# A change to a kernel

A Trainium2 kernel in raw Bass. Each change is traced through the code before it is run; then its result is given, and at the end why.

## The inputs

From the reference program:

~~~python
kernel_name = 'mk_conv_seq_d2_conv_nhwc192_r4_908793'
~~~

The reference program's inputs, by name, type and shape:

~~~text
x: float32 [32, 56, 56, 48]
L0_conv_W1: float32 [16, 48]
L0_conv_b1: float32 [16]
L0_conv_W2: float32 [16, 16]
L0_conv_b2: float32 [16]
L0_conv_mask_token: float32 [8, 16]
L0_conv_Wh: float32 [2304, 16]
L0_conv_bh: float32 [2304]
L0_conv_Wd: float32 [16, 48]
L0_conv_bd: float32 [16]
L0_conv_Wu: float32 [48, 16]
L0_conv_bu: float32 [48]
L1_conv_ln1_g: float32 [48]
L1_conv_ln1_b: float32 [48]
L1_conv_w_qkv: float32 [48, 144]
L1_conv_b_qkv: float32 [144]
L1_conv_bias_table: float32 [169, 6]
L1_conv_w_proj: float32 [48, 48]
L1_conv_b_proj: float32 [48]
L1_conv_ln2_g: float32 [48]
L1_conv_ln2_b: float32 [48]
L1_conv_w_ffn1: float32 [3, 3, 48, 192]
L1_conv_bn1_scale: float32 [192]
L1_conv_bn1_shift: float32 [192]
L1_conv_w_ffn2: float32 [1, 1, 192, 48]
L1_conv_bn2_scale: float32 [48]
L1_conv_bn2_shift: float32 [48]
~~~

## The kernel

This version passes the check below. Parts that the changes do not touch are left out, as marked.

~~~python
from contextlib import ExitStack
import numpy as np
import concourse.bass as bass
from concourse import mybir
F32 = mybir.dt.float32
F32R = mybir.dt.float32r
ALU = mybir.AluOpType
ACT = mybir.ActivationFunctionType
AX = mybir.AxisListType
B, H, W, C = 32, 56, 56, 48
D, M = 16, 8
WS, SHIFT, HEADS = 7, 3, 6
HD = C // HEADS
HID = 4 * C
N = WS * WS
NWC = W // WS
HW = H * W
# ... lines 18 to 21 left out
PAIRS = GI // 2
GROUPS = B // GI
P1 = 2 * C
R1 = 8
T1 = R1 * W
C1 = H // R1
STORES = 3
BO = 64
PP = BO + C
T2 = WS * W
RC = H // WS
CHUNKS = RC * B // 2
OP = BO + C + HEADS
HN = HEADS * N
DUOS = NWC // 2
YW = W + 2
TY = WS * YW
XP = W + SHIFT
# ... lines 40 to 53 left out
PACK1 = Pack({
# ... lines 55 to 57 left out
    "same_image": (GI * M, 128), "same_k": (128, 128), "image": (128, GI), "ci": (128, 2 * D),
    "spread_ci": (D, 128),
})
PACK2 = Pack({
    "wq": (PP, PP), "wk": (PP, PP), "wv": (PP, 2 * C), "wvd": (PP, PP), "wp": (PP, PP),
    "g1": (PP, 1), "be1": (PP, 1), "bq": (PP, 1), "bk": (PP, 1), "bv": (PP, 1), "bp": (PP, 1),
    "g2": (PP, 1), "be2": (PP, 1), "rel": (2 * N, HN), "masked": (2 * N, 4 * N),
# ... lines 65 to 72 left out
def layer0(nc, x, pack, x1s):
    ctx = ExitStack()
    with ctx:
        def sb(name, shape, dtype=F32):
            return ctx.enter_context(nc.sbuf_tensor(name, shape, dtype))
        def sem(name):
            return ctx.enter_context(nc.semaphore(name))
# ... lines 80 to 85 left out
        down_hi = sb("down_hi", [128, H + 2, W + 2], F32R)
        down_lo = sb("down_lo", [128, H + 2, W + 2], F32R)
# ... lines 88 to 101 left out
        ps = [ctx.enter_context(nc.psum_tensor(f"pa{i}", [128, 512], F32)) for i in range(8)]
        weights_in = sem("l0_weights_in")
        x_in = [sem(f"l0_x_in{k}") for k in range(2)]
        x_out = [sem(f"l0_x_out{k}") for k in range(2)]
        pad_zero = sem("l0_pad_zero")
        in_mm, w2_done, mt_done = sem("in_mm"), sem("w2_done"), sem("mt_done")
        wu_hi_set, wu_set, down_hi_set, down_split = sem("wu_hi_set"), sem("wu_set"), sem("down_hi_set"), sem("down_split")
        conv_hi_set, conv_split = sem("conv_hi_set"), sem("conv_split")
        relu_done, down_done, feat_done, logit_done = sem("relu_done"), sem("down_done"), sem("feat_done"), sem("logit_done")
        lmax_done, nmax_done, exp_done, rsum_done, msel_done = (
            sem("lmax_done"), sem("nmax_done"), sem("l0_exp_done"), sem("rsum_done"), sem("msel_done"))
        msum_done, part_done, mwf_done, mdiag_done = sem("msum_done"), sem("part_done"), sem("mwf_done"), sem("mdiag_done")
        rep_done, mrep_done, cw_done = sem("rep_done"), sem("mrep_done"), sem("cw_done")
        cw_hi_set, cw_lo_set, cwt_hi_set, cwt_set = sem("cw_hi_set"), sem("cw_lo_set"), sem("cwt_hi_set"), sem("cwt_set")
        conv_done, gelu_done, up_done, x1_done = sem("conv_done"), sem("gelu_done"), sem("up_done"), sem("x1_done")
# ... lines 117 to 120 left out
        def cols(c):
            return slice(c * T1, (c + 1) * T1)
        block = ctx.enter_context(nc.Block())
        @block.sync
        def _(sp):
            sp.dma_start(cw[:, :], pack).then_inc(weights_in, 16)
            def load(k, g):
                for p in range(PAIRS):
                    sp.dma_start(xt[k][:, p, :], x[bass.ds((g * PAIRS + p) * P1, P1), :]).then_inc(x_in[k], 16)
            def store(k, g):
                whole = (RC - 1) * T2
                start, wrap = SHIFT * W, SHIFT * W
                for p in range(PAIRS):
                    pair = g * PAIRS + p
                    sp.dma_start(x1s[0:RC - 1, pair, :, :].rearrange("n c t -> c n t"),
                                 xt[k][:, p, start:start + whole].rearrange("c (n t) -> c n t", n=RC - 1)).then_inc(x_out[k], 16)
                    sp.dma_start(x1s[RC - 1, pair, :, 0:T2 - wrap], xt[k][:, p, start + whole:HW]).then_inc(x_out[k], 16)
                    sp.dma_start(x1s[RC - 1, pair, :, T2 - wrap:T2], xt[k][:, p, 0:wrap]).then_inc(x_out[k], 16)
            for k in range(2):
                load(k, k)
            for g in range(GROUPS):
                k = g % 2
                sp.wait_ge(x1_done, (g + 1) * C1 * PAIRS + 1)
                store(k, g)
                if g + 2 < GROUPS:
                    sp.wait_ge(x_out[k], (g // 2 + 1) * PAIRS * STORES * 16)
                    load(k, g + 2)
            for k in range(2):
                sp.wait_ge(x_out[k], GROUPS // 2 * PAIRS * STORES * 16)
        @block.gpsimd
        def _(pool):
# ... lines 152 to 154 left out
            with pool.Fori(0, GROUPS) as g:
                for c in range(C1):
                    inner = (slice(None), slice(1 + c * R1, 1 + (c + 1) * R1), slice(1, 1 + W))
                    pool.wait_ge(down_hi_set, g * C1 + c + 1)
                    pool.tensor_tensor(down_lo[inner], mid[:, c % 2, :].rearrange("q (r n) -> q r n", r=R1), down_hi[inner],
                                       ALU.subtract).then_inc(down_split, 1)
                for c in range(C1):
                    pool.wait_ge(conv_hi_set, g * C1 + c + 1)
                    pool.tensor_tensor(conv_lo[:, c % 2, :], mid[:, c % 2, :], conv_hi[:, c % 2, :],
                                       ALU.subtract).then_inc(conv_split, 1)
        @block.tensor
        def _(pe):
            pe.wait_ge(weights_in, 16)
            pe.wait_ge(wu_set, 1)
            with pe.Fori(0, GROUPS // 2) as gg:
                for k in range(2):
# ... lines 171 to 210 left out
                    for c in range(C1 + 1):
                        if c < C1:
                            if c >= 2:
                                pe.wait_ge(gelu_done, g * C1 + c - 1)
                            for i, (weights, image) in enumerate(((cwt_hi, down_hi), (cwt_hi, down_lo), (cwt_lo, down_hi))):
                                if c == 0 and i == 2:
                                    pe.wait_ge(cwt_set, g + 1)
                                for t in range(TAPS):
                                    mm = pe.matmul(ps[c % 2][:, 0:T1], weights[:, t, :, :].rearrange("q i c -> q (i c)"),
                                                   image[:, c * R1 + t // 3:c * R1 + t // 3 + R1, t % 3:t % 3 + W],
                                                   start=i == 0 and t == 0, stop=i == 2 and t == TAPS - 1)
                            mm.then_inc(conv_done, 1)
                        if c >= 1:
                            pe.wait_ge(conv_split, g * C1 + c)
                            for p in range(PAIRS):
                                if c >= 2:
                                    pe.wait_ge(x1_done, (g * C1 + c - 2) * PAIRS + p + 2)
                                rows = slice(p * P1, (p + 1) * P1)
                                for i, (weights, image) in enumerate(((wu_hi, conv_hi), (wu_lo, conv_hi), (wu_hi, conv_lo))):
                                    mm = pe.matmul(ps[2 + p][0:P1, 0:T1], weights[:, rows], image[:, (c - 1) % 2, :],
# ... lines 231 to 233 left out
        def _(act):
            act.wait_ge(weights_in, 16)
            act.wait_ge(pad_zero, 1)
            with act.Fori(0, GROUPS // 2) as gg:
                for k in range(2):
                    g = gg * 2 + k
                    for c in range(C1):
                        if c >= 2:
                            act.wait_ge(down_split, g * C1 + c - 1)
                        for q in range(2):
                            act.wait_ge(in_mm, (g * C1 + c) * 2 + q + 1)
                            for i in range(2):
                                rows = slice(64 * q + 32 * i, 64 * q + 32 * i + 32)
                                ins = act.activation(mid[rows, c % 2, :], ps[2 * (c % 2) + q][64 * i + 32:64 * i + 64, 0:T1],
                                                     ACT.Gelu_apprx_sigmoid, bias=w("bd")[rows, :])
                            ins.then_inc(down_done, 1)
                        act.wait_ge(down_done, (g * C1 + c) * 2 + 2)
                        act.activation(down_hi[:, 1 + c * R1:1 + (c + 1) * R1, 1:1 + W],
                                       mid[:, c % 2, :].rearrange("q (r n) -> q r n", r=R1), ACT.Copy).then_inc(down_hi_set, 1)
# ... lines 253 to 263 left out
        def _(dve):
            dve.engine_nop().then_inc(x1_done, 1)
            dve.wait_ge(weights_in, 16)
            dve.tensor_copy(wu_hi[:, :], w("wu")).then_inc(wu_hi_set, 1)
            dve.wait_ge(wu_hi_set, 1)
            dve.tensor_tensor(wu_lo[:, :], w("wu"), wu_hi[:, :], ALU.subtract).then_inc(wu_set, 1)
            with dve.Fori(0, GROUPS // 2) as gg:
                for k in range(2):
                    g = gg * 2 + k
                    for c in range(C1 + 2):
                        if c < C1:
                            if c >= 2:
                                dve.wait_ge(w2_done, g * C1 + c - 1)
                            for q in range(2):
                                dve.wait_ge(down_done, (g * C1 + c) * 2 + q + 1)
                                for i in range(2):
                                    rows = slice(64 * q + 32 * i, 64 * q + 32 * i + 32)
                                    ins = dve.tensor_scalar(hidden[rows, c % 2, :], ps[2 * (c % 2) + q][64 * i:64 * i + 32, 0:T1],
                                                            w("b1")[rows, :], 0.0, op0=ALU.add, op1=ALU.max)
                                ins.then_inc(relu_done, 1)
# ... lines 284 to 308 left out
                    dve.tensor_scalar(mdiag[:, :], w("image"), mwf[:, 0:1], None, op0=ALU.mult).then_inc(mdiag_done, 1)
# ... lines 310 to 318 left out
                    dve.tensor_tensor(cw_lo[:, :, :], conv_weights, cw_hi[:, :, :], ALU.subtract).then_inc(cw_lo_set, 1)
                    image = w("image")
                    for i in range(GI):
                        ins = dve.tensor_scalar(cwt_hi[:, :, i, :], cw_hi[:, :, :], image[:, i:i + 1], None, op0=ALU.mult)
                    ins.then_inc(cwt_hi_set, 1)
                    dve.wait_ge(cw_lo_set, g + 1)
                    for i in range(GI):
                        ins = dve.tensor_scalar(cwt_lo[:, :, i, :], cw_lo[:, :, :], image[:, i:i + 1], None, op0=ALU.mult)
                    ins.then_inc(cwt_set, 1)
# ... lines 328 to 333 left out
def attention(nc, x1s, pack, x2s, ys):
    ctx = ExitStack()
    with ctx:
        def sb(name, shape):
            return ctx.enter_context(nc.sbuf_tensor(name, shape, F32))
        def sem(name):
            return ctx.enter_context(nc.semaphore(name))
        cw = sb("cw2", [128, PACK2.width])
        wqs, wks, wvs = sb("wqs", [PP, PP]), sb("wks", [PP, PP]), sb("wvs", [PP, 2 * C])
        bqs, bks, bvs, bps = sb("bqs", [PP, 1]), sb("bks", [PP, 1]), sb("bvs", [PP, 1]), sb("bps", [PP, 1])
        bias = sb("bias", [2 * N, 2, 2, HN])
        xin = [sb(f"xin{a}", [PP, WS, XP]) for a in range(2)]
        xres = [sb(f"xres{a}", [PP, WS, W]) for a in range(2)]
        xc = sb("xc", [PP, T2])
        sq = sb("sq", [PP, T2])
        lnv = sb("lnv", [PP, T2])
        rstd = sb("rstd", [PP, T2])
        h = sb("h", [PP, NWC, 2, N])
        ks = sb("ks", [PP, NWC, N])
        qbd = [sb(f"qbd{a}", [PP, NWC, 2 * N]) for a in range(2)]
        kex = [sb(f"kex{a}", [PP, NWC, HEADS, N]) for a in range(2)]
        vex = [sb(f"vex{a}", [2 * N, NWC, HEADS // 2, 2 * BO]) for a in range(2)]
        s_sb = [sb(f"s{i}", [2 * N, 2, HN]) for i in range(2)]
        mx = [sb(f"mx{i}", [2 * N, 2, HEADS]) for i in range(2)]
        pt = [sb(f"pt{i}", [2 * N, 2 * HN + OP - 2 * N]) for i in range(2)]
        osb = [sb(f"osb{a}", [OP, WS, W]) for a in range(2)]
        lnd = sb("lnd", [PP, T2])
        rden = sb("rden", [PP, T2])
        odiv = sb("odiv", [PP, T2])
        xo = [sb(f"xo{a}", [PP, WS, W]) for a in range(2)]
        xc2, sq2, lnv2, rstd2 = sb("xc2", [PP, T2]), sb("sq2", [PP, T2]), sb("lnv2", [PP, T2]), sb("rstd2", [PP, T2])
        y = [sb(f"y{a}", [PP, WS, YW]) for a in range(2)]
        ps_s = [ctx.enter_context(nc.psum_tensor(f"ps_s{i}", [128, 512], F32)) for i in range(3)]
# ... lines 367 to 373 stand in the diff
        x2_out = [sem(f"x2_out{a}") for a in range(2)]
        y_out = [sem(f"y_out{a}") for a in range(2)]
        wrapped, xres_set = sem("wrapped"), sem("xres_set")
        center_mm, xc_copied, squared, var_mm, ln_done, rstd_done, h_done, h_twice = (
            sem("center_mm"), sem("xc_copied"), sem("squared"), sem("var_mm"), sem("ln_done"), sem("rstd_done"), sem("h_done"),
            sem("h_twice"))
        q_mm, q_set, k_mm, k_set, v_mm, v_set, kex_set = (
            sem("q_mm"), sem("q_set"), sem("k_mm"), sem("k_set"), sem("v_mm"), sem("v_set"), sem("kex_set"))
        o_set, den_mm, lnd_done, rden_set, odiv_set, proj_mm, x2_set = (
            sem("o_set"), sem("den_mm"), sem("lnd_done"), sem("rden_set"), sem("odiv_set"), sem("proj_mm"), sem("x2_set"))
        center2_mm, xc2_copied, squared2, var2_mm, ln2_done, rstd2_done, ymul_done, y_set = (
            sem("center2_mm"), sem("xc2_copied"), sem("squared2"), sem("var2_mm"), sem("ln2_done"), sem("rstd2_done"),
            sem("ymul_done"), sem("y_set"))
        s_mm, s_biased, max_done, shifted, exp_done, t_mm, pt_set, pv_mm = (
            sem("s_mm"), sem("s_biased"), sem("max_done"), sem("shifted"), sem("exp_done"), sem("t_mm"), sem("pt_set"), sem("pv_mm"))
        def w(name):
            return PACK2.at(cw, name)
        pairs = B // 2
        def each_chunk(body):
            split = (RC - 1) * pairs // 2
            last = CHUNKS // 2 - 1
            body(0, 0, 0, 0)
            body(1, 0, 1, 0)
            for low, start, end in ((0, 1, split), (1, split, last)):
                with body.engine.Fori(start, end) as m:
                    body(m * 2, m, 0, low)
                    body(m * 2 + 1, m, 1, low)
            body(CHUNKS - 2, last, 0, 1)
            body(CHUNKS - 1, last, 1, 1)
        def at_edges(n):
            if isinstance(n, int):
                return n >= 2, n >= 1, n + 1 < CHUNKS, n + 2 < CHUNKS
            return True, True, True, True
        def windows(ap):
            return ap.rearrange("c (r w k) -> c w r k", r=WS, w=NWC)
        block = ctx.enter_context(nc.Block())
        @block.sync
        def _(sp):
            sp.dma_start(cw[:, :], pack).then_inc(weights_in, 16)
            def load(n, a):
                for i in range(2):
                    sp.dma_start(xin[a][BO * i:BO * i + C, :, 0:W],
                                 x1s[n, C * i:C * i + C, :].rearrange("c (r n) -> c r n", r=WS)).then_inc(x_in[a], 16)
            def store(n, a):
                sp.wait_ge(x2_set, n + 1)
                sp.wait_ge(y_set, n + 1)
                for i in range(2):
                    sp.dma_start(x2s[n, C * i:C * i + C, :].rearrange("c (r n) -> c r n", r=WS),
                                 xo[a][BO * i:BO * i + C, :, :]).then_inc(x2_out[a], 16)
                    sp.dma_start(ys[n, C * i:C * i + C, :].rearrange("c (r n) -> c r n", r=WS),
                                 y[a][BO * i:BO * i + C, :, :]).then_inc(y_out[a], 16)
            def load_ahead(n, a):
# ... lines 426 to 432 stand in the diff
            load_ahead(1, 1)
            with sp.Fori(1, CHUNKS // 2 - 1) as m:
                for a in range(2):
                    load_ahead(m * 2 + a, a)
                    store(m * 2 + a - 2, a)
            for n in range(CHUNKS - 4, CHUNKS):
                store(n, n % 2)
            for a in range(2):
                sp.wait_ge(x2_out[a], CHUNKS // 2 * 32)
                sp.wait_ge(y_out[a], CHUNKS // 2 * 32)
# ... lines 443 to 455 stand in the diff
                for win in range(NWC):
                    for o in (C, BO + C):
                        ins = pool.tensor_copy(vex[a][:, win, :, o:o + HEADS], ones)
            ins.then_inc(vones_set, 1)
            def twice(n):
                pool.wait_ge(rstd_done, n + 1)
                if at_edges(n)[1]:
                    pool.wait_ge(v_mm, n * 2)
                pool.tensor_tensor(h[:, :, 1, :].rearrange("c w (r k) -> c w r k", r=WS), windows(xc[:, :]), windows(rstd[:, :]),
                                   ALU.mult).then_inc(h_twice, 1)
            def keys(n, a):
                pool.wait_ge(k_set, n + 1)
                if at_edges(n)[0]:
                    pool.wait_ge(s_mm, n * NWC - NWC)
                for win in range(NWC):
                    pool.tensor_tensor(kex[a][:, win, :, :],
                                       ks[:, win, :].unsqueeze(1).to_broadcast([PP, HEADS, N]),
                                       w("head").unsqueeze(2).to_broadcast([PP, HEADS, N]), ALU.mult).then_inc(kex_set, 1)
            def divide(n, a):
                pool.wait_ge(rden_set, n + 1)
                if at_edges(n)[1]:
                    pool.wait_ge(proj_mm, n)
                pool.tensor_tensor(odiv[:, :], osb[a][0:PP, :, :].rearrange("c r n -> c (r n)"), rden[:, :],
                                   ALU.mult).then_inc(odiv_set, 1)
            def normalize2(n, m, a):
                pool.wait_ge(rstd2_done, n + 1)
                if at_edges(n)[0]:
                    pool.wait_ge(y_out[a], m * 32)
                pool.tensor_tensor(y[a][:, :, 1:1 + W], xc2[:, :].rearrange("c (r n) -> c r n", r=WS),
                                   rstd2[:, :].rearrange("c (r n) -> c r n", r=WS), ALU.mult).then_inc(ymul_done, 1)
            def body(n, m, a, low):
# ... lines 487 to 504 left out
        def _(pe):
            pe.wait_ge(weights_in, 16)
# ... lines 507 to 513 left out
            def scores(n, d, a):
# ... lines 515 to 517 left out
                for win in (2 * d, 2 * d + 1):
                    if win >= 3:
                        pe.wait_ge(s_biased, n * NWC + win - 2)
                    elif at_edges(n)[1]:
                        pe.wait_ge(s_biased, n * NWC + (-1, 0, -2)[win])
                    pe.matmul(ps_s[win % 3][0:2 * N, 0:HN], qbd[a][:, win, :],
                              kex[a][:, win, :, :].rearrange("c h k -> c (h k)"), start=True, stop=True).then_inc(s_mm, 1)
            def transposes(n, d):
                t = n * DUOS + d
                pe.wait_ge(exp_done, t + 1)
                if not isinstance(n, int) or t >= 1:
                    pe.wait_ge(pt_set, t)
                for i in range(2):
                    for j in range(HEADS // 2):
                        part = slice(j * 2 * N, (j + 1) * 2 * N)
                        mm = pe.transpose(ps_t[0:2 * N, i, part], s_sb[d % 2][:, i, part], w("ident"))
                mm.then_inc(t_mm, 1)
            def values(n, d, a):
# ... lines 536 to 539 left out
                if d % 2 == 0 and (not isinstance(n, int) or t >= 2):
                    pe.wait_ge(o_set, n * 2 + d // 2)
                for i in range(2):
                    win = 2 * d + i
                    for j in range(HEADS // 2):
                        start = i * HN + j * 2 * N
                        mm = pe.matmul(ps_o[0:OP, (win % 4) * OP:(win % 4 + 1) * OP], vex[a][:, win, j, 0:OP],
                                       pt[d % 2][:, start:start + OP], start=j == 0, stop=j == HEADS // 2 - 1)
                mm.then_inc(pv_mm, 1)
            def misc(bank, lhs, rhs, signal):
                pe.matmul(ps_m[bank][0:PP, 0:T2], lhs, rhs, start=True, stop=True).then_inc(signal, 1)
            def center(n, a):
                pe.wait_ge(wrapped, n + 1)
                misc(0, w("center"), xin[a][:, :, SHIFT:XP], center_mm)
# ... lines 554 to 584 left out
            def body(n, m, a, low):
# ... lines 586 to 634 left out
            pe.wait_ge(vones_set, 1)
# ... lines 636 to 652 left out
        def _(act):
            act.preload_act_table_set("natural_log_exp_and_others")
            def wrap(n, m, a):
                act.wait_ge(x_in[a], m * 32 + 32)
                act.activation(xin[a][:, :, W:XP], xin[a][:, :, 0:SHIFT], ACT.Copy).then_inc(wrapped, 1)
# ... lines 658 to 669 left out
            def queries(n, a):
# ... lines 671 to 673 left out
                for i in range(2):
                    rows = slice(BO * i, BO * i + C)
# ... lines 676 to 683 left out
            def outputs(n, half, a):
                act.wait_ge(pv_mm, n * DUOS + 2 * half + 2)
                for i, rows in enumerate((slice(0, BO), slice(BO, OP))):
                    ins = act.activation(
# ... lines 688 to 690 left out
                ins.then_inc(o_set, 1)
# ... lines 692 to 701 left out
            def transposed(n, d):
                t = n * DUOS + d
                act.wait_ge(t_mm, t + 1)
                if not isinstance(n, int) or t >= 2:
                    act.wait_ge(pv_mm, t - 1)
                act.activation(pt[d % 2][:, 0:2 * HN].rearrange("q (w n) -> q w n", w=2), ps_t[0:2 * N, :, 0:HN],
# ... lines 708 to 722 left out
            def body(n, m, a, low):
                before2, before, after, after2 = at_edges(n)
                if before:
                    transposed(n - 1, 2)
                    exps(n - 1, 3)
                if after:
                    centered(n + 1)
                if before:
                    transposed(n - 1, 3)
                if before2:
                    centered2(n - 2)
                exps(n, 0)
                if after:
                    rsqrt(n + 1)
                if before:
                    outputs(n - 1, 1, 1 - a)
                exps(n, 1)
                if before2:
                    ln2(n - 2)
                transposed(n, 0)
                if before2:
                    rsqrt2(n - 2)
                if after:
                    queries(n + 1, 1 - a)
                if before:
                    reciprocals(n - 1)
                exps(n, 2)
                transposed(n, 1)
                if after:
                    keys(n + 1)
                if after2:
# ... lines 754 to 760 stand in the diff
            rsqrt(0)
            queries(0, 0)
            keys(0)
            body.engine = act
            each_chunk(body)
            n = CHUNKS - 1
            transposed(n, 2)
            exps(n, 3)
            centered2(n - 1)
            transposed(n, 3)
            ln2(n - 1)
            rsqrt2(n - 1)
            outputs(n, 1, 1)
            reciprocals(n)
            centered2(n)
            ln2(n)
# ... lines 777 to 782 stand in the diff
            dve.tensor_scalar(wvs[:, :], w("wv"), w("g1"), None, op0=ALU.mult).then_inc(folded, 1)
            masked = w("masked").rearrange("q (s k) -> q s k", s=4)
            for s in range(4):
                dve.tensor_tensor(bias[:, s // 2, s % 2, :].rearrange("q (h k) -> q h k", h=HEADS),
                                  w("rel").rearrange("q (h k) -> q h k", h=HEADS),
                                  masked[:, s, :].unsqueeze(1).to_broadcast([2 * N, HEADS, N]), ALU.add).then_inc(tables, 1)
            dve.wait_ge(bias_mm, 1)
            dve.tensor_scalar(bqs[:, :], ps_m[0][0:PP, 0:1], w("bq"), SCALE, op0=ALU.add, op1=ALU.mult).then_inc(biases, 1)
            dve.tensor_scalar(bks[:, :], ps_m[0][0:PP, 1:2], w("bk"), None, op0=ALU.add).then_inc(biases, 1)
            dve.tensor_scalar(bvs[:, :], ps_m[0][0:PP, 2:3], w("bv"), None, op0=ALU.add).then_inc(biases, 1)
            dve.wait_ge(bp_mm, 1)
# ... lines 794 to 800 stand in the diff
                i = d % 2
                for k in range(2):
                    win = 2 * d + k
                    dve.wait_ge(s_mm, n * NWC + win + 1)
                    if k == 0 and (not isinstance(n, int) or t >= 2):
                        dve.wait_ge(t_mm, t - 1)
                    dve.tensor_tensor(s_sb[i][:, k, :], ps_s[win % 3][0:2 * N, 0:HN],
                                      bias[:, low, int(win == NWC - 1), :], ALU.add).then_inc(s_biased, 1)
            def shift(n, d):
                t = n * DUOS + d
                i = d % 2
                s4 = s_sb[i][:, :, :].rearrange("q w (h k) -> q (w h) k", h=HEADS)
                dve.wait_ge(s_biased, n * NWC + 2 * d + 2)
                mxi = mx[i][:, :, :].rearrange("q w h -> q (w h)")
                dve.tensor_reduce(mxi, s4, AX.X, ALU.max).then_inc(max_done, 1)
                dve.wait_ge(max_done, t + 1)
                dve.tensor_tensor(s4, s4, mxi.unsqueeze(2).to_broadcast([2 * N, 2 * HEADS, N]),
                                  ALU.subtract).then_inc(shifted, 1)
            def normalize(n):
                dve.wait_ge(rstd_done, n + 1)
                if at_edges(n)[1]:
                    dve.wait_ge(v_mm, n * 2)
                dve.tensor_tensor(h[:, :, 0, :].rearrange("c w (r k) -> c w r k", r=WS), windows(xc[:, :]), windows(rstd[:, :]),
                                  ALU.mult).then_inc(h_done, 1)
            def residual(n, m, a):
                dve.wait_ge(proj_mm, n + 1)
                dve.wait_ge(xres_set, n + 1)
                if at_edges(n)[0]:
# ... lines 829 to 833 left out
            def residual_in(n, a):
# ... lines 835 to 837 left out
                dve.tensor_scalar(xres[a][:, :, :], xin[a][:, :, SHIFT:XP], bps[:, 0:1], None, op0=ALU.add).then_inc(xres_set, 1)
            def value_rows(n, half, a):
# ... lines 840 to 843 left out
                to = vex[a][:, half * 4:half * 4 + 4, :, :]
                for head in range(HEADS):
                    own = slice(head * HD, (head + 1) * HD)
                    ins = dve.tensor_scalar(
                        to[:, :, head // 2, 0:2 * BO].rearrange("q w (i c) -> q w i c", i=2)[:, :, :, own],
                        rows[:, :, :, own], w("couple")[:, head % 2:head % 2 + 1], None, op0=ALU.mult)
                ins.then_inc(v_set, 1)
# ... lines 851 to 854 left out
            def body(n, m, a, low):
                before2, before, after, _ = at_edges(n)
                for d in range(2):
                    add_tables(n, d, low)
                    shift(n, d)
                if after:
                    normalize(n + 1)
                add_tables(n, 2, low)
                shift(n, 2)
                if before2:
                    y_affine(n - 2, a)
                add_tables(n, 3, low)
                if after:
                    value_rows(n + 1, 0, 1 - a)
                shift(n, 3)
                if after:
                    value_rows(n + 1, 1, 1 - a)
                if before:
                    residual(n - 1, m - 1 + a, 1 - a)
                if after:
                    residual_in(n + 1, 1 - a)
            normalize(0)
            residual_in(0, 0)
            dve.wait_ge(vones_set, 1)
            value_rows(0, 0, 0)
            value_rows(0, 1, 0)
            body.engine = dve
            each_chunk(body)
            n = CHUNKS - 1
            y_affine(n - 1, 0)
            residual(n, CHUNKS // 2 - 1, 1)
            y_affine(n, 1)
def feed_forward(nc, x2s, ys, pack, out):
    ctx = ExitStack()
    with ctx:
        def sb(name, shape, dtype=F32):
            return ctx.enter_context(nc.sbuf_tensor(name, shape, dtype))
        def sem(name):
            return ctx.enter_context(nc.semaphore(name))
# ... lines 894 to 905 stand in the diff
        xr = [sb(f"xr{a}", [C, HW]) for a in range(2)]
        hid = sb("hid", [half, slots, T1])
# ... lines 908 to 921 stand in the diff
            return tile[:, :].rearrange("q (k m) -> q k m", k=3)
        block = ctx.enter_context(nc.Block())
# ... lines 924 to 952 stand in the diff
                sp.dma_start(xr[a][:, edge:edge + mid].rearrange("c (n t) -> c n t", n=RC - 1),
# ... lines 954 to 969 stand in the diff
                    load_x(m + 1, a)
            for a in range(2):
                sp.wait_ge(result, (B - 2 + a) * C1 + C1)
                sp.dma_start(out[B - 2 + a, :, :], xr[a][:, :]).then_inc(out_done[a], 16)
            for a in range(2):
                sp.wait_ge(out_done[a], B // 2 * 16)
        @block.gpsimd
# ... lines 977 to 983 stand in the diff
                    pool.tensor_tensor(hid_lo[:, U % slots, :], hid[:, U % slots, :], hid_hi[:, U % slots, :],
                                       ALU.subtract).then_inc(hid_lo_set, 1)
            with pool.Fori(0, B // 2) as m:
                images(m)
        @block.tensor
        def _(pe):
            def convolve(bank, a, c, k):
                rows = slice(c * R1, (c + 1) * R1)
                hidden = slice(k * half, (k + 1) * half)
                def pixels(tile, kw):
                    return tile.rearrange("q (r n) -> q r n", r=H)[:, rows, kw:kw + W]
                for kw in range(3):
                    for i, (weights, image) in enumerate(((wa_hi, ya_hi), (wa_hi, ya_lo), (wa_lo, ya_hi))):
                        pe.matmul(ps_h[bank][0:half, 0:T1], by_column(weights)[:, kw, hidden],
                                  pixels(image[a][:, :], kw), start=kw == 0 and i == 0, stop=False)
                pe.matmul(ps_h[bank][0:half, 0:T1], wb_hi[:, hidden], pixels(yb_sp[a][:, :], 0), start=False, stop=False)
                pe.matmul(ps_h[bank][0:half, 0:T1], wb_lo[:, hidden], pixels(yb_sp[a][:, :], 0),
                          start=False, stop=True).then_inc(h_mm, 1)
            def feed_back(t, T):
                pe.wait_ge(hid_lo_set, 2 * t + 2)
                if not isinstance(t, int) or t >= 2:
                    pe.wait_ge(result, t - 1)
                for k in range(2):
                    slot, m = (2 * T + k) % slots, slice(k * C, (k + 1) * C)
                    for i, (weights, hidden) in enumerate(((wf_hi, hid_hi), (wf_lo, hid_hi), (wf_hi, hid_lo))):
                        mm = pe.matmul(ps_f[T % 2][0:C, 0:T1], weights[:, m], hidden[:, slot, :],
                                       start=k == 0 and i == 0, stop=k == 1 and i == 2)
# ... lines 1011 to 1018 stand in the diff
                            if not isinstance(m, int) or t * 2 + k >= slots:
                                pe.wait_ge(gelu_done, t * 2 + k - slots + 1)
                            convolve((2 * T + k) % slots, a, c, k)
                        if not isinstance(m, int) or t >= 1:
                            feed_back(t - 1, (T - 1) % (2 * C1))
            pe.wait_ge(w_lo_set, 3)
            images(0)
            with pe.Fori(1, B // 2) as m:
                images(m)
            feed_back(B * C1 - 1, 2 * C1 - 1)
        @block.scalar
        def _(act):
            def images(m):
                for U in range(4 * C1):
                    u = m * (4 * C1) + U
                    act.wait_ge(h_mm, u + 1)
                    if not isinstance(m, int) or u >= slots:
                        act.wait_ge(f_mm, m * (2 * C1) + (U - slots) // 2 + 1)
                    act.activation(hid[:, U % slots, :], ps_h[U % slots][0:half, 0:T1], ACT.Gelu,
                                   bias=w("t1")[:, U % 2:U % 2 + 1], scale=w("s1")[:, U % 2:U % 2 + 1]).then_inc(gelu_done, 1)
                    act.wait_ge(gelu_done, u + 1)
                    act.activation(hid_hi[:, U % slots, :], hid[:, U % slots, :], ACT.Copy).then_inc(hid_hi_set, 1)
            act.wait_ge(weights_in, 16)
            images(0)
            with act.Fori(1, B // 2) as m:
                images(m)
# ... lines 1045 to 1051 stand in the diff
            dve.tensor_copy(wf_hi[:, :], w("wf2")).then_inc(w_hi_set, 1)
            dve.wait_ge(w_hi_set, 3)
# ... lines 1054 to 1071 stand in the diff
            def image_done(m, a, split_next):
                image = m * 2 + a
                dve.wait_ge(shift_added, image + 1)
                for c in range(C1):
                    dve.wait_ge(f_mm, image * C1 + c + 1)
# ... lines 1077 to 1086 stand in the diff
                    image_done(m, a, True)
            for a in range(2):
                add_shift(B // 2 - 1, a)
                image_done(B // 2 - 1, a, a == 0)
def program(nc, x, pack1, pack2, pack3, out):
    scratch = (RC, B // 2, 2 * C, T2)
    x1s = nc.dram_tensor("x1_chunks", scratch, F32, kind="Internal").ap()
    x2s = nc.dram_tensor("x2_chunks", scratch, F32, kind="Internal").ap()
    ys = nc.dram_tensor("y_chunks", (RC, B // 2, 2 * C, TY), F32, kind="Internal").ap()
    def chunks(s):
        return s.rearrange("n p c t -> (n p) c t")
    layer0(nc, x, pack1, x1s)
    attention(nc, chunks(x1s), pack2, chunks(x2s), chunks(ys))
    feed_forward(nc, x2s, ys, pack3, out)
def packed_layer0(W1, b1, W2, b2, mask_token, Wh, bh, Wd, bd, Wu, bu):
    w1d = np.zeros((2, C, 2, 2, D), np.float32)
    wu = np.zeros((GI, D, PAIRS, 2, C), np.float32)
    w2 = np.zeros((GI, D, GI, D), np.float32)
    mt = np.zeros((GI, D, GI, M), np.float32)
    for i in range(GI):
        p, a = divmod(i, 2)
        wu[i, :, p, a, :] = Wu.T
        w2[i, :, i, :] = W2.T
        mt[i, :, i, :] = mask_token.T
    for a in range(2):
        w1d[a, :, 0, a, :] = W1.T
        w1d[a, :, 1, a, :] = Wd.T
    wh = Wh.reshape(D, D, TAPS, D).transpose(1, 3, 2, 0).reshape(2, 128, TAPS * D).transpose(1, 0, 2)
    bht = bh.reshape(D, D, TAPS).transpose(1, 2, 0)
# ... lines 1116 to 1119 left out
    return PACK1.filled({
# ... lines 1121 to 1123 left out
        "image": np.kron(np.eye(GI), np.ones((D, 1))), "ci": ci, "spread_ci": spread,
    })
def both(v):
    out = np.zeros((PP,) + v.shape[1:], np.float32)
    out[0:C] = v
    out[BO:PP] = v
    return out
def diagonal(v):
    out = np.zeros((PP, PP), np.float32)
    out[0:C, 0:C] = v
    out[BO:PP, BO:PP] = v
    return out
def packed_attention(ln1_g, ln1_b, w_qkv, b_qkv, bias_table, w_proj, b_proj, ln2_g, ln2_b):
# ... lines 1137 to 1146 left out
    wv[BO:PP, C:] = w_qkv[:, 2 * C:]
# ... lines 1148 to 1153 left out
    for o in (0, BO):
        den[o + C:o + C + HEADS, o:o + C] = head.T
    den[C, C:BO] = 1
    third = [slice(i * C, (i + 1) * C) for i in range(3)]
# ... lines 1158 to 1167 left out
def packed_feed_forward(w_ffn1, bn1_scale, bn1_shift, w_ffn2, bn2_scale, bn2_shift):
    rest = 128 - 2 * C
# ... lines 1170 to 1172 left out
    wb = both(taps[:, 2, rest:].reshape(C, HID))
# ... lines 1174 to 1178 left out
def kernel(x, **weights):
# ... lines 1180 to 1197 left out
    return np.ascontiguousarray(result.results[0]["out"].transpose(0, 2, 1)).reshape(B, H, W, C)
~~~

## The check

Each version is built for the chip and then run in the instruction-level simulator with its race detector on. The run must end, and the outputs must be finite and agree with the reference within bounds. A version can fail by a data race, a semaphore race, a deadlock, NaN or inf, wrong values, a read of memory that it has not written, or a refusal by the build. The simulator fills memory that was never written with NaN and refuses most reads of bytes that still belong to an earlier tile.

## Change 1, to the kernel above

~~~diff
--- before.py
+++ after.py
@@ -367,7 +367,7 @@
         ps_t = ctx.enter_context(nc.psum_tensor("ps_t", [128, 2, 512], F32))
         ps_o = ctx.enter_context(nc.psum_tensor("ps_o", [128, 512], F32))
         ps_m = [ctx.enter_context(nc.psum_tensor(f"ps_m{i}", [128, 512], F32)) for i in range(2)]
-        weights_in, zeroed, vones_set = sem("at_weights_in"), sem("at_zeroed"), sem("vones_set")
+        weights_in, xin_zeroed, zeroed, vones_set = sem("at_weights_in"), sem("xin_zeroed"), sem("at_zeroed"), sem("vones_set")
         folded, bias_mm, biases, bp_mm, tables, pad_set = (
             sem("folded"), sem("bias_mm"), sem("biases"), sem("bp_mm"), sem("tables"), sem("pad_set"))
         x_in = [sem(f"at_x_in{a}") for a in range(2)]
@@ -426,7 +426,7 @@
                 sp.wait_ge(xres_set, n + 1)
                 sp.wait_ge(center_mm, n + 1)
                 load(n + 2, a)
-            sp.wait_ge(zeroed, 1)
+            sp.wait_ge(xin_zeroed, 1)
             load(0, 0)
             load(1, 1)
             load_ahead(0, 0)
@@ -443,13 +443,14 @@
         @block.gpsimd
         def _(pool):
             for a in range(2):
+                ins = pool.memset(xin[a][:, :, :], 0.0)
+            ins.then_inc(xin_zeroed, 1)
+            for a in range(2):
                 pool.memset(qbd[a][:, :, :], 0.0)
-                pool.memset(vex[a][:, :, :, :], 0.0)
                 pool.memset(y[a][:, :, :], 0.0)
-                pool.memset(pt[a][:, 2 * HN:], 0.0)
-                ins = pool.memset(xin[a][:, :, :], 0.0)
+                ins = pool.memset(pt[a][:, 2 * HN:], 0.0)
             ins.then_inc(zeroed, 1)
-            pool.wait_ge(zeroed, 1)
+            pool.wait_ge(zeroed, 2)
             pool.wait_ge(weights_in, 16)
             ones = w("vones").rearrange("q (j h) -> q j h", j=HEADS // 2)
             for a in range(2):
@@ -754,7 +755,8 @@
                     wrap(n + 2, m + 1, a)
                 outputs(n, 0, a)
             act.wait_ge(weights_in, 16)
-            act.wait_ge(zeroed, 1)
+            act.wait_ge(zeroed, 2)
+            act.wait_ge(xin_zeroed, 1)
             wrap(0, 0, 0)
             wrap(1, 0, 1)
             centered(0)
@@ -777,6 +779,9 @@
             rsqrt2(n)
         @block.vector
         def _(dve):
+            for a in range(2):
+                ins = dve.memset(vex[a][:, :, :, :], 0.0)
+            ins.then_inc(zeroed, 1)
             dve.wait_ge(weights_in, 16)
             dve.tensor_scalar(wqs[:, :], w("wq"), w("g1"), SCALE, op0=ALU.mult, op1=ALU.mult).then_inc(folded, 1)
             dve.tensor_scalar(wks[:, :], w("wk"), w("g1"), None, op0=ALU.mult).then_inc(folded, 1)
@@ -794,7 +799,7 @@
             dve.tensor_scalar(bps[:, :], ps_m[0][0:PP, 3:4], w("bp"), None, op0=ALU.add).then_inc(biases, 1)
             dve.wait_ge(biases, 4)
             dve.wait_ge(tables, 4)
-            dve.wait_ge(zeroed, 1)
+            dve.wait_ge(zeroed, 2)
             dve.engine_nop().then_inc(pad_set, 1)
             def add_tables(n, d, low):
                 t = n * DUOS + d
@@ -894,12 +899,13 @@
         half = HID // 2
         rest = 128 - 2 * C
         slots = 4
+        first_rows = 2 * R1
         cw = sb("cw3", [128, PACK3.width])
         wa_hi, wa_lo = sb("wa_hi", [128, 3 * HID], F32R), sb("wa_lo", [128, 3 * HID], F32R)
         wb_hi, wb_lo = sb("wb_hi", [PP, HID], F32R), sb("wb_lo", [PP, HID], F32R)
         wf_hi, wf_lo = sb("wf_hi", [half, 2 * C], F32R), sb("wf_lo", [half, 2 * C], F32R)
         ya = sb("ya", [128, H * YW])
-        yb = sb("yb", [PP, H * YW])
+        yb = sb("yb", [BO, H * YW])
         ya_hi = [sb(f"ya_hi{a}", [128, H * YW], F32R) for a in range(2)]
         ya_lo = [sb(f"ya_lo{a}", [128, H * YW], F32R) for a in range(2)]
         yb_sp = [sb(f"yb_sp{a}", [PP, H * YW], F32R) for a in range(2)]
@@ -908,14 +914,16 @@
         hid_hi, hid_lo = sb("hid_hi", [half, slots, T1], F32R), sb("hid_lo", [half, slots, T1], F32R)
         ps_h = [ctx.enter_context(nc.psum_tensor(f"ps_h{i}", [128, 512], F32)) for i in range(slots)]
         ps_f = [ctx.enter_context(nc.psum_tensor(f"ps_f{i}", [128, 512], F32)) for i in range(2)]
-        weights_in, zeroed, w_hi_set, w_lo_set = sem("ff_weights_in"), sem("ff_zeroed"), sem("w_hi_set"), sem("w_lo_set")
-        y_in = sem("y_in")
+        weights_in, ya_zeroed, yb_zeroed = sem("ff_weights_in"), sem("ya_zeroed"), sem("yb_zeroed")
+        w_hi_set, w_lo_set = sem("w_hi_set"), sem("w_lo_set")
+        ya_in, yb_in = sem("ya_in"), sem("yb_in")
         x2_in = [sem(f"x2_in{a}") for a in range(2)]
         out_done = [sem(f"out_done{a}") for a in range(2)]
         ya_hi_set, yb_hi_set, y_lo_set = sem("ya_hi_set"), sem("yb_hi_set"), sem("y_lo_set")
+        first_hi_set, first_lo_set = sem("first_hi_set"), sem("first_lo_set")
         h_mm, gelu_done, f_mm, shift_added, result = sem("h_mm"), sem("ff_gelu_done"), sem("f_mm"), sem("shift_added"), sem("result")
         hid_hi_set, hid_lo_set = sem("hid_hi_set"), sem("hid_lo_set")
-        Y_DMAS, X_DMAS = 27, 3
+        Y_DMAS, X_DMAS = 9, 3
         def w(name):
             return PACK3.at(cw, name)
         def by_column(tile):
@@ -924,29 +932,28 @@
         @block.sync
         def _(sp):
             sp.dma_start(cw[:, :], pack).then_inc(weights_in, 16)
-            sp.wait_ge(zeroed, 2)
-            def load_rows(pair, a, tile, first, channels, shift, move):
+            def load_rows(pair, a, tile, first, channels, shift, move, signal):
                 count = channels.stop - channels.start
                 src = ys[:, pair, a * C + channels.start:a * C + channels.stop, :]
                 mid = (RC - 1) * WS
                 to = (SHIFT + 1 - shift) * YW - move
                 sp.dma_start(tile[first:first + count, to:to + mid * YW].rearrange("c (n t) -> c n t", n=RC - 1),
-                             src[0:RC - 1, :, :].rearrange("n c t -> c n t")).then_inc(y_in, 16)
+                             src[0:RC - 1, :, :].rearrange("n c t -> c n t")).then_inc(signal, 16)
                 low = H - SHIFT - mid - (1 if shift == 0 else 0)
                 to += mid * YW
-                sp.dma_start(tile[first:first + count, to:to + low * YW], src[RC - 1, :, 0:low * YW]).then_inc(y_in, 16)
+                sp.dma_start(tile[first:first + count, to:to + low * YW], src[RC - 1, :, 0:low * YW]).then_inc(signal, 16)
                 skip = 1 if shift == 2 else 0
                 start = (H - SHIFT - mid + skip) * YW + move
                 size = (SHIFT - skip) * YW - move
                 to = (skip + 1 - shift) * YW
-                sp.dma_start(tile[first:first + count, to:to + size], src[RC - 1, :, start:start + size]).then_inc(y_in, 16)
-            def load_y(pair, a):
-                load_rows(pair, a, ya, 0, slice(0, C), 0, 0)
-                load_rows(pair, a, ya, C, slice(0, C), 1, 0)
-                load_rows(pair, a, ya, 2 * C, slice(0, rest), 2, 0)
-                for first in (0, BO):
-                    for kw in range(3):
-                        load_rows(pair, a, yb, first + kw * (C - rest), slice(rest, C), 2, kw)
+                sp.dma_start(tile[first:first + count, to:to + size], src[RC - 1, :, start:start + size]).then_inc(signal, 16)
+            def load_ya(pair, a):
+                load_rows(pair, a, ya, 0, slice(0, C), 0, 0, ya_in)
+                load_rows(pair, a, ya, C, slice(0, C), 1, 0, ya_in)
+                load_rows(pair, a, ya, 2 * C, slice(0, rest), 2, 0, ya_in)
+            def load_yb(pair, a):
+                for kw in range(3):
+                    load_rows(pair, a, yb, kw * (C - rest), slice(rest, C), 2, kw, yb_in)
             def load_x(pair, a):
                 src = x2s[:, pair, a * C:(a + 1) * C, :]
                 mid, edge = (RC - 1) * T2, SHIFT * W
@@ -954,16 +961,21 @@
                              src[0:RC - 1, :, :].rearrange("n c t -> c n t")).then_inc(x2_in[a], 16)
                 sp.dma_start(xr[a][:, edge + mid:HW], src[RC - 1, :, 0:T2 - edge]).then_inc(x2_in[a], 16)
                 sp.dma_start(xr[a][:, 0:edge], src[RC - 1, :, T2 - edge:T2]).then_inc(x2_in[a], 16)
-            load_y(0, 0)
+            sp.wait_ge(ya_zeroed, 1)
+            load_ya(0, 0)
+            sp.wait_ge(yb_zeroed, 1)
+            load_yb(0, 0)
             load_x(0, 0)
             load_x(0, 1)
             sp.wait_ge(y_lo_set, 2)
-            load_y(0, 1)
+            load_ya(0, 1)
+            load_yb(0, 1)
             with sp.Fori(0, B // 2 - 1) as m:
                 for a in range(2):
                     image = m * 2 + a
                     sp.wait_ge(y_lo_set, image * 2 + 4)
-                    load_y(m + 1, a)
+                    load_ya(m + 1, a)
+                    load_yb(m + 1, a)
                     sp.wait_ge(result, image * C1 + C1)
                     sp.dma_start(out[image, :, :], xr[a][:, :]).then_inc(out_done[a], 16)
                     sp.wait_ge(out_done[a], m * 16 + 16)
@@ -977,7 +989,7 @@
         def _(pool):
             for row in (0, H - 1):
                 ins = pool.memset(ya[:, row * YW:(row + 1) * YW], 0.0)
-            ins.then_inc(zeroed, 1)
+            ins.then_inc(ya_zeroed, 1)
             def images(m):
                 for U in range(4 * C1):
                     pool.wait_ge(hid_hi_set, m * (4 * C1) + U + 1)
@@ -1011,8 +1023,14 @@
                 mm.then_inc(f_mm, 1)
             def images(m):
                 for a in range(2):
-                    pe.wait_ge(y_lo_set, m * 4 + a * 2 + 2)
+                    start = isinstance(m, int) and a == 0
+                    if start:
+                        pe.wait_ge(first_lo_set, 2)
+                    else:
+                        pe.wait_ge(y_lo_set, m * 4 + a * 2 + 2)
                     for c in range(C1):
+                        if start and c == first_rows // R1:
+                            pe.wait_ge(y_lo_set, 2)
                         T = a * C1 + c
                         t = m * (2 * C1) + T
                         for k in range(2):
@@ -1045,7 +1063,7 @@
         @block.vector
         def _(dve):
             dve.memset(yb[:, (H - 1) * YW - 2:], 0.0)
-            dve.memset(yb[BO // 2:BO, 0:(H - 1) * YW - 2], 0.0).then_inc(zeroed, 1)
+            dve.memset(yb[BO // 2:BO, 0:(H - 1) * YW - 2], 0.0).then_inc(yb_zeroed, 1)
             dve.wait_ge(weights_in, 16)
             dve.tensor_copy(wa_hi[:, :], w("wa")).then_inc(w_hi_set, 1)
             dve.tensor_copy(wb_hi[:, :], w("wb")).then_inc(w_hi_set, 1)
@@ -1054,18 +1072,27 @@
             dve.tensor_tensor(wf_lo[:, :], w("wf2"), wf_hi[:, :], ALU.subtract).then_inc(w_lo_set, 1)
             dve.tensor_tensor(wa_lo[:, :], w("wa"), wa_hi[:, :], ALU.subtract).then_inc(w_lo_set, 1)
             dve.tensor_tensor(wb_lo[:, :], w("wb"), wb_hi[:, :], ALU.subtract).then_inc(w_lo_set, 1)
-            def split_hi_a(image, a):
-                dve.wait_ge(y_in, image * (Y_DMAS * 16) + Y_DMAS * 16)
-                dve.tensor_copy(ya_hi[a][:, :], ya[:, :]).then_inc(ya_hi_set, 1)
-            def split_hi_b(image, a):
-                dve.tensor_copy(yb_sp[a][:, :], yb[:, :]).then_inc(yb_hi_set, 1)
-            def split_lo_a(image, a):
-                dve.wait_ge(ya_hi_set, image + 1)
-                dve.tensor_tensor(ya_lo[a][:, :], ya[:, :], ya_hi[a][:, :], ALU.subtract).then_inc(y_lo_set, 1)
-            def split_lo_b(image, a):
-                dve.wait_ge(yb_hi_set, image + 1)
-                dve.tensor_tensor(yb_sp[a][BO:PP, :], yb[BO:PP, :], yb_sp[a][BO:PP, :], ALU.subtract).then_inc(y_lo_set, 1)
-            steps = (split_hi_a, split_hi_b, split_lo_a, split_lo_b)
+            def split_hi_a(a, px, signal):
+                return dve.tensor_copy(ya_hi[a][:, px], ya[:, px]).then_inc(signal, 1)
+            def split_hi_b(a, px, signal):
+                return dve.tensor_copy(yb_sp[a][0:BO, px], yb[:, px]).then_inc(signal, 1)
+            def split_lo_a(a, px, signal):
+                return dve.tensor_tensor(ya_lo[a][:, px], ya[:, px], ya_hi[a][:, px], ALU.subtract).then_inc(signal, 1)
+            def split_lo_b(a, px, signal):
+                return dve.tensor_tensor(yb_sp[a][BO:PP, px], yb[0:C, px], yb_sp[a][0:C, px], ALU.subtract).then_inc(signal, 1)
+            def split(image, a, step, px=slice(0, H * YW)):
+                if step == 0:
+                    dve.wait_ge(ya_in, image * (Y_DMAS * 16) + Y_DMAS * 16)
+                    split_hi_a(a, px, ya_hi_set)
+                elif step == 1:
+                    dve.wait_ge(yb_in, image * (Y_DMAS * 16) + Y_DMAS * 16)
+                    split_hi_b(a, px, yb_hi_set)
+                elif step == 2:
+                    dve.wait_ge(ya_hi_set, image + 1)
+                    split_lo_a(a, px, y_lo_set)
+                else:
+                    dve.wait_ge(yb_hi_set, image + 1)
+                    split_lo_b(a, px, y_lo_set)
             def add_shift(m, a):
                 dve.wait_ge(x2_in[a], m * (X_DMAS * 16) + X_DMAS * 16)
                 dve.tensor_scalar(xr[a][:, :], xr[a][:, :], w("t2"), None, op0=ALU.add).then_inc(shift_added, 1)
@@ -1077,10 +1104,19 @@
                     cols = slice(c * T1, (c + 1) * T1)
                     dve.scalar_tensor_tensor(out=xr[a][:, cols], in0=ps_f[(a * C1 + c) % 2][0:C, 0:T1], scalar=w("s2"),
                                              in1=xr[a][:, cols], op0=ALU.mult, op1=ALU.add).then_inc(result, 1)
-                    if split_next and 1 <= c <= len(steps):
-                        steps[c - 1](image + 1, 1 - a)
-            for step in steps:
-                step(0, 0)
+                    if split_next and 1 <= c <= 4:
+                        split(image + 1, 1 - a, c - 1)
+            first, others = slice(0, first_rows * YW), slice(first_rows * YW, H * YW)
+            dve.wait_ge(ya_in, Y_DMAS * 16)
+            split_hi_a(0, first, first_hi_set)
+            dve.wait_ge(first_hi_set, 1)
+            split_lo_a(0, first, first_lo_set)
+            dve.wait_ge(yb_in, Y_DMAS * 16)
+            split_hi_b(0, first, first_hi_set)
+            dve.wait_ge(first_hi_set, 2)
+            split_lo_b(0, first, first_lo_set)
+            for step in range(4):
+                split(0, 0, step, others)
             with dve.Fori(0, B // 2 - 1) as m:
                 for a in range(2):
                     add_shift(m, a)
~~~

### Trace

1. Hunks in diff order.
 - Attention semaphores: `xin_zeroed` is added.
 - Sync: the first loads wait `xin_zeroed` instead of `zeroed`.
 - GpSimd: the `xin` memsets come first with their own signal, `vex` leaves the list, `pt` is last, and the engine waits `zeroed` 2.
 - Scalar: waits `zeroed` 2 and `xin_zeroed` 1.
 - Vector: two `vex` memsets with an increment of `zeroed`, and a later wait for 2.
 - Feed-forward: `first_rows` is 16, `yb` shrinks from 112 to 64 partitions, and `zeroed` and `y_in` each split in two.
 - `first_hi_set` and `first_lo_set` are new, and `Y_DMAS` is 9.
 - Loads split into `load_ya` and `load_yb`; the second copy of yb rows at 64 is gone.
 - PE: the first image waits `first_lo_set`, then `y_lo_set` at c == 2.
 - Vector: the split functions take a pixel slice and image 0 is split in two parts.

2. `xin`. Is either tile loaded before its memset? GpSimd runs memset xin[0], memset xin[1], and only the second increments. Each Q7 core serves its own 16 partitions of every instruction and starts the next one after its share of the last, as the Trainium skill's GPSIMD page says. The second memset completes when all eight cores are done, so xin[0] is done as well. Sync's `sp.wait_ge(xin_zeroed, 1)` precedes `load(0, 0)`.

3. Readers of `xin`. Scalar's `wrap` follows its waits on `xin_zeroed` and `x_in`. PE's `center` waits `wrapped`, so rows 48 to 63 are zeroed by then. `residual_in` on Vector reads all 112 rows; its own waits are left out, but Vector has passed `zeroed` 2, which needs GpSimd's last memset, issued after both `xin` memsets and done on every core after them.

4. `zeroed` now has two incrementers, GpSimd (+1) and Vector (+1). Could a wait be met by the wrong one? Every printed wait asks for 2, the total, so both must have arrived. Nothing clears it in between. Vector's increment depends on nothing, GpSimd's on nothing, and each wait stands after that engine's own increment: no cycle.

5. `vex`. Writers are the Vector memset, GpSimd `tensor_copy(vex..., ones)`, and Vector `value_rows`. GpSimd copies after `pool.wait_ge(zeroed, 2)`, so after the memset. `value_rows(0, 0, 0)` follows `dve.wait_ge(vones_set, 1)`, and Vector itself waited `zeroed` 2, which includes its own memset's completion. PE waits `vones_set`. Any PE wait in lines 507 to 513 is not printed; the printed chain is `pad_set`, raised after `zeroed` 2.

6. `qbd`, `y` and the tail of `pt` stay in the GpSimd group, covered by `zeroed` 2 for Scalar (`queries`, `transposed`) and for GpSimd's own `normalize2`. The memset of `vex` on Vector is an ordinary 98-partition SBUF write from partition 0.

7. Shrunk `yb`: are bytes read that nobody wrote? rest = 32 and C - rest = 16, so the DMAs fill rows kw*16 to kw*16+15, that is 0 to 47. For shift 2 and move kw: the middle goes from 2*58-kw to 51*58-kw, the low part of 4 rows to 55*58-kw, and the wrapped part from 0 to 2*58-kw. Columns 0 to 55*58-kw are covered; the tail from 55*58-2 is covered by `yb[:, (H - 1) * YW - 2:]`. Rows 48 to 63 come from the memset of `yb[BO // 2:BO, ...]` plus that tail. Every byte of 64 rows is written.

8. The memsets overlap DMA bytes (rows 32 to 47, and two tail columns). `sp.wait_ge(yb_zeroed, 1)` precedes `load_yb(0, 0)`. Only the second memset increments; Vector is a strict FIFO and, per the Trainium skill's VectorE page, the next op does not start until the pipe empties, so the first is over. `ya` rows 0 and 55 are likewise behind `ya_zeroed`.

9. `yb_sp` has 112 rows. `split_hi_b` writes 0 to 63 and `split_lo_b` writes 64 to 111: complete. The lo values are yb[0:48] minus yb_sp[0:48], with rows 0 to 47 holding exactly what the removed second copy held, so the low part matches the halves of `wb`. Rows 48 to 63 are zero.

10. Operand legality of `split_lo_b`: both SBUF inputs start at partition 0, same quadrant, so the hang of two inputs in different quadrants does not arise. The output starts at 64 with 48 rows, staying under 112. Output quadrants differing from input already occur in `hidden[rows, ...]` from `ps[...][64 * i:...]`; the Trainium skill's held-instruction model covers differing starts as timing.

11. Does the lo read follow the hi write? For the first part, `first_hi_set` 1 precedes `split_lo_a` and 2 precedes `split_lo_b`. For others, step 2 waits `ya_hi_set` 1 and step 3 waits `yb_hi_set` 1. Later images raise each once, so image + 1 holds: after image 0 it is 1, image 1 waits 2.

12. Counts on DMA semaphores: each load issues 3 calls of 3 DMAs, 9*16 = 144 on `ya_in` and on `yb_in`. Image 0 waits 144, image 1 waits 288, image 31 waits 4608. Can image 1's DMAs fill image 0's count? They start after `y_lo_set` 2, after Vector passed both waits. In the loop, image+2 loads after image*2+4, the value after image+1 is split. Clean.

13. Overwriting `ya` while the first part is still being read: Sync waits `y_lo_set` 2, not `first_lo_set`. Both first-part subtractions precede the others on the Vector queue, which is FIFO with the drain of step 8; their reads have ended when the later ones complete.

14. PE on image 0: `first_lo_set` 2 means both lo parts done, and hence the hi parts. c = 0 reads rows 0 to 7, c = 1 rows 8 to 15, columns kw to kw+55, at most 57, inside 16*58 = 928. At c == 2 the PE waits `y_lo_set` 2. Meanwhile Vector writes columns from 928 on: no shared byte. For a = 1 the wait is 4; in the loop m*4+2 and +4, unchanged.

15. Buffer reuse: `split` for image+1 into 1-a runs inside `image_done(image)`, after results of image; those come after all convolutions of image-1. Its c-1 runs 0 to 3, as before. The last image passes a == 0 as `split_next`, ending splits at image 31.

16. Deadlock: Vector's first splits wait only on DMAs, which wait only on memsets. PE's `feed_back(2)` needs `result` 1, produced after the splits, which do not need PE. No cycle.

17. Weighing: no printed line leaves a fault. The riskiest new access is PE reading the first 16 rows while Vector fills the rest, closed by `if start and c == first_rows // R1:` with its `y_lo_set` wait. The remaining doubt is the left-out PE and `residual_in` waits. A pass is forecast.

Verdict before the run: it passes the check (chance of passing: 90 in 100).

### Result

The version passed the check.

## Why change 1 passed

A near version failed with a semaphore race:

~~~text
SemaphoreRace: Activation (I-3798) waits for semaphore $141 at_zeroed >= 1, which can be met by DVE (I-4387) (incremented it to 1) and also by Pool (I-2410) (incremented it to 2): on hardware the wait may pass after either.
~~~

From that version to this one:

~~~diff
--- before.py
+++ after.py
@@ -756,5 +756,5 @@
                 outputs(n, 0, a)
             act.wait_ge(weights_in, 16)
-            act.wait_ge(zeroed, 1)
+            act.wait_ge(zeroed, 2)
             act.wait_ge(xin_zeroed, 1)
             wrap(0, 0, 0)
~~~

After the change `zeroed` has two sources. GpSimd raises it after the `qbd`, `y` and `pt` memsets, and Vector raises it after the `vex` memsets. The Scalar wait, like those on GpSimd and Vector, asked for 1 when GpSimd was the only source.

The near version kept `act.wait_ge(zeroed, 1)`. Its message says that wait I-3798 can be met by DVE I-4387, which took the semaphore to 1, and also by Pool I-2410, which took it to 2. One increment from either engine would release Scalar, so passing would not show that GpSimd's group was done. Scalar later writes `pt` in `transposed`, but only columns `0:2 * HN`, which the memset of `pt[a][:, 2 * HN:]` does not touch. The bodies of `queries` that would show its target are left out.

The passing version has `act.wait_ge(zeroed, 2)`. Two is the total of both increments and nothing printed clears the semaphore, so the wait needs both whatever their order. The GpSimd and Vector waits are also for 2. `xin` has its own one-source semaphore, `xin_zeroed`.

The deciding rule comes from the message: a wait that increments of different engines can each meet is a race when the increment it did not count is ordered neither after the wait nor after the increments it counted. No run of the near version on a chip is shown.

The trace in hindsight. The forecast was right. Step 4 decided it: three waits for 2 against two increments.

Its phrase "each wait stands after that engine's own increment" is false for Scalar, which has no increment of `zeroed`; the absence of a cycle still holds.

Steps 8 and 13 lean on "the next op does not start until the pipe empties". The VectorE page adds that an instruction that is not held starts earlier. In step 8 the second `yb` memset starts at partition 32 after one at 0, so that page's model holds it. In step 13 the first `split_lo_b` writes from partition 64 between writes from partition 0, so the model holds it and the `split_hi_a` after it.

Step 6 names `transposed` beside the tail of `pt`, but `transposed` writes only columns `0:2 * HN`; PE reads the tail in `values`.

Step 16's "wait only on DMAs" is false: `dve.wait_ge(first_hi_set, 1)` waits on Vector's own copy, harmlessly.

Steps 3 and 5 touched left-out lines. The result settles those doubts for the simulator only.

To carry over. When initialisation is split so that a second engine also raises a semaphore, recheck every wait on it, on every engine: a wait kept at the old count can be met by either source when nothing orders their increments, while a wait for the total needs both.
